# A change to a kernel

A Trainium2 kernel in Tile. Each change is traced through the code before it is run; then its result is given, and at the end why.

## The inputs

From the reference program:

~~~python
kernel_name = 'mk_conv_preact_d2_conv_nhwc128_a2a4be'
~~~

The reference program's inputs, by name, type and shape:

~~~text
x: float32 [1, 256, 256, 128]
L0_conv_ln_scale: float32 [128]
L0_conv_ln_bias: float32 [128]
L0_conv_Wq: float32 [128, 128]
L0_conv_Wk: float32 [128, 128]
L0_conv_Wv: float32 [128, 128]
L0_conv_Wb: float32 [128, 4]
L0_conv_Wg: float32 [128, 128]
L0_conv_Wo: float32 [128, 128]
L1_conv_w_in: float32 [512, 128]
L1_conv_conv_w: float32 [256, 1, 3, 3]
L1_conv_conv_b: float32 [256]
L1_conv_x_proj_w: float32 [4, 40, 256]
L1_conv_dt_w: float32 [4, 256, 8]
L1_conv_dt_b: float32 [4, 256]
L1_conv_A_logs: float32 [1024, 16]
L1_conv_Ds: float32 [1024]
L1_conv_ln_w: float32 [256]
L1_conv_ln_b: float32 [256]
L1_conv_w_out: float32 [128, 256]
~~~

## The kernel

This version passes the check below. Parts that the changes do not touch are left out, as marked.

~~~python
import math
from contextlib import ExitStack
import numpy as np
import concourse.bass as bass
import concourse.tile as tile
from concourse import mybir
from concourse._compat import with_exitstack
F32 = mybir.dt.float32
AF = mybir.ActivationFunctionType
ALU = mybir.AluOpType
AX = mybir.AxisListType
PSUM = bass.MemoryType.PSUM
ds = bass.ds
P = 128
N = 256
NT = N * N
C = 128
H, HD = 4, 32
DI = 256
NH = DI // P
DS = 16
DR = 8
KD = 4
RC = DR + DS
T = 512
BLK = 2048
NB = NT // BLK
SPB = BLK // T
EPS = 1e-5
def bcast(ap, axis, shape):
    return ap.unsqueeze(axis).to_broadcast(shape)
class Consts:
    pass
def load_consts(tc, pool, io):
    nc = tc.nc
    c = Consts()
    c.ident = pool.tile([P, P], F32, name="ident")
    nc.sync.dma_start(out=c.ident, in_=io["c_ident"])
    c.group = pool.tile([P, P], F32, name="group")
    nc.sync.dma_start(out=c.group, in_=io["c_group"])
    c.eps = pool.tile([P, 1], F32, name="eps")
    nc.vector.memset(c.eps, EPS)
    c.gn1 = pool.tile([P, 2], F32, name="gn1")
    c.gn2 = pool.tile([P, 2], F32, name="gn2")
    return c
def finish_group_stats(tc, pool, psum, c, stats, gn):
    nc = tc.nc
    mv = pool.tile([P, 2], F32, name="mv")
    nc.vector.bn_aggr(mv, stats)
    ps = psum.tile([P, 2], F32, name="gps")
    nc.tensor.matmul(ps[:, 0:1], c.group, mv[:, 0:1], start=True, stop=True)
    nc.vector.tensor_copy(gn[:, 0:1], ps[:, 0:1])
    d = pool.tile([P, 1], F32, name="d")
    nc.vector.tensor_tensor(d, mv[:, 0:1], gn[:, 0:1], ALU.subtract)
    t = pool.tile([P, 1], F32, name="t")
    nc.vector.scalar_tensor_tensor(t, d, d, mv[:, 1:2], ALU.mult, ALU.add)
    ps2 = psum.tile([P, 2], F32, name="gps")
    nc.tensor.matmul(ps2[:, 0:1], c.group, t, start=True, stop=True)
    sd = pool.tile([P, 1], F32, name="sd")
    nc.scalar.activation(sd, ps2[:, 0:1], AF.Sqrt, bias=c.eps)
    nc.vector.reciprocal(gn[:, 1:2], sd)
def group_stats(tc, io, c):
    nc = tc.nc
    x = io["x"].rearrange("b h w c -> (b h w) c")
    with tc.tile_pool(name="a_sb", bufs=3) as sb, tc.tile_pool(name="a_st", bufs=1) as one, tc.tile_pool(
        name="a_ps", bufs=3, space=PSUM
    ) as psum, tc.tile_pool(name="a_ps1", bufs=1, space=PSUM) as psum1:
        stats = one.tile([P, NT // T, 6], F32, name="stats")
        for b in range(NB):
            xb = sb.tile([P, BLK // P, C], F32, name="xb")
            nc.sync.dma_start(out=xb, in_=x[b * BLK : (b + 1) * BLK, :].rearrange("(j p) c -> p j c", p=P))
            xt = sb.tile([P, BLK], F32, name="xt")
            for s in range(SPB):
                ps = psum.tile([P, T], F32, name="ps")
# ... lines 75 to 80 left out
def pair_norm(tc, io, c):
    nc = tc.nc
    with tc.tile_pool(name="b_w", bufs=1) as wp, tc.tile_pool(name="b_io", bufs=3) as iop, tc.tile_pool(
        name="b_sb", bufs=3
    ) as sb, tc.tile_pool(name="b_cen", bufs=4, space=PSUM) as pcen, tc.tile_pool(
        name="b_ps", bufs=2, space=PSUM
    ) as psum:
        center = wp.tile([P, P], F32, name="center")
        nc.sync.dma_start(out=center, in_=io["c_center"])
        mean = wp.tile([P, P], F32, name="mean")
        nc.sync.dma_start(out=mean, in_=io["c_mean"])
        wb = wp.tile([P, H], F32, name="wb")
        nc.sync.dma_start(out=wb, in_=io["Wb"])
        lns = wp.tile([P, 2], F32, name="lns")
# ... lines 95 to 97 left out
        off = psum.tile([P, T], F32, name="var")
        nc.tensor.matmul(off[:, 0:1], center, c.gn1[:, 0:1], start=True, stop=True)
        cb = wp.tile([P, 1], F32, name="cb")
# ... lines 101 to 103 left out
        def load(b):
            if b < NB:
                xts[b] = iop.tile([P, BLK], F32, name="xt")
                nc.sync.dma_start(out=xts[b], in_=io["xT"][:, b * BLK : (b + 1) * BLK])
        def part(i):
            return i // SPB, slice(i % SPB * T, (i % SPB + 1) * T)
        def centered(i):
            b, cs = part(i)
            if i % SPB == 0:
                load(b + 2)
            cens[i] = pcen.tile([P, T], F32, name="cen")
            nc.tensor.matmul(cens[i], center, xts[b][:, cs], start=True, stop=True)
            sqs[i] = sb.tile([P, T], F32, name="sq")
            nc.scalar.activation(sqs[i], cens[i], AF.Square, bias=cb)
        def deviation(i):
            var = psum.tile([P, T], F32, name="var")
            nc.tensor.matmul(var, mean, sqs.pop(i), start=True, stop=True)
            rs = rss[i] = sb.tile([P, T], F32, name="rs")
            nc.scalar.activation(rs, var, AF.Ln, bias=c.eps)
            nc.scalar.activation(rs, rs, AF.Exp, scale=-0.5)
        def scaled(i):
            b, cs = part(i)
            if i % SPB == 0:
                zns[b] = iop.tile([P, BLK], F32, name="zn")
                bis[b] = iop.tile([H, BLK], F32, name="bi")
            zr = sb.tile([P, T], F32, name="zr")
            nc.vector.scalar_tensor_tensor(zr, cens.pop(i), cb, rss.pop(i), ALU.add, ALU.mult)
            nc.gpsimd.tensor_scalar(zns[b][:, cs], zr, lns[:, 0:1], lns[:, 1:2], ALU.mult, ALU.add)
        def biased(i):
            b, cs = part(i)
            pb = psum.tile([P, T], F32, name="pb")
            nc.tensor.matmul(pb[0:H, :], wb, zns[b][:, cs], start=True, stop=True)
            nc.vector.tensor_copy(bis[b][:, cs], pb[0:H, :])
            if i % SPB == SPB - 1:
                nc.sync.dma_start(out=io["znT"][:, b * BLK : (b + 1) * BLK], in_=zns.pop(b))
                nc.sync.dma_start(out=io["bias"][:, b * BLK : (b + 1) * BLK], in_=bis.pop(b))
# ... lines 140 to 148 left out
def attention(tc, io, c):
    nc = tc.nc
    NJ = N // P
    GB = 4
    RB = BLK // N
    with tc.tile_pool(name="c_w", bufs=1) as wp, tc.tile_pool(name="c_io", bufs=2) as iop, tc.tile_pool(
        name="c_sb", bufs=2
    ) as sb, tc.tile_pool(name="c_a", bufs=4) as ap, tc.tile_pool(
        name="c_pj", bufs=1, space=PSUM
    ) as pj, tc.tile_pool(name="c_sc", bufs=2, space=PSUM) as pscore, tc.tile_pool(
        name="c_tp", bufs=2, space=PSUM
    ) as ptr, tc.tile_pool(name="c_o", bufs=1, space=PSUM) as po:
        w = {}
        for name in ("Wq", "Wk", "Wv", "Wg", "Wo"):
            w[name] = wp.tile([P, P], F32, name=name)
            nc.sync.dma_start(out=w[name], in_=io[name])
        bias = wp.tile([P, NJ, H, N], F32, name="bias")
# ... lines 166 to 171 left out
        with tc.For_i(0, NB // GB, 1, name="rows") as it:
            zts, xts, gates, x1s, sts, qkvs, ats, gos, ans = {}, {}, {}, {}, {}, {}, {}, {}, {}
            def block(g):
                zts[g] = iop.tile([P, BLK], F32, name="zt")
                nc.sync.dma_start(out=zts[g], in_=io["znT"][:, ds(it * (GB * BLK) + g * BLK, BLK)])
                xts[g] = iop.tile([P, BLK], F32, name="xt")
                nc.sync.dma_start(out=xts[g], in_=io["xT"][:, ds(it * (GB * BLK) + g * BLK, BLK)])
                gates[g] = iop.tile([P, BLK], F32, name="gate")
                for s in range(SPB):
                    cs = slice(s * T, (s + 1) * T)
                    pg = pj.tile([P, T], F32, name="pj")
                    nc.tensor.matmul(pg, w["Wg"], zts[g][:, cs], start=True, stop=True)
                    nc.scalar.activation(gates[g][:, cs], pg, AF.Sigmoid)
                x1s[g] = iop.tile([P, BLK], F32, name="x1")
                sts[g] = iop.tile([P, SPB, 6], F32, name="st")
            def project(g, s):
                zt = zts[g]
                cs = slice(s * T, (s + 1) * T)
                pq = pj.tile([P, T], F32, name="pj")
                nc.tensor.matmul(pq, w["Wq"], zt[:, cs], start=True, stop=True)
                qs = sb.tile([P, T], F32, name="qs")
                nc.scalar.activation(qs, pq, AF.Copy, scale=1.0 / math.sqrt(HD))
                pk = pj.tile([P, T], F32, name="pj")
                nc.tensor.matmul(pk, w["Wk"], zt[:, cs], start=True, stop=True)
                kt = sb.tile([P, T], F32, name="kt")
                nc.vector.tensor_copy(kt, pk)
                pv = pj.tile([P, T // P, P], F32, name="pj")
                for m in range(T // P):
                    nc.tensor.matmul(
                        pv[:, m, :], zt[:, s * T + m * P : s * T + (m + 1) * P], w["Wv"], start=True, stop=True
                    )
                v = sb.tile([P, T // P, P], F32, name="v")
                nc.vector.tensor_copy(v, pv)
                qkvs[g, s] = qs, kt, v
            def scores(g, s, r):
                qs, kt, _ = qkvs[g, s]
                sc = [ap.tile([P, H, N], F32, name="sc") for _ in range(NJ)]
                nm = [ap.tile([P, H], F32, name="nm") for _ in range(NJ)]
                for hh in range(H // 2):
                    ps = pscore.tile([P, 2, T], F32, name="ps")
# ... lines 212 to 235 left out
                for jt in range(NJ):
                    ex = ap.tile([P, H, N], F32, name="ex")
                    sm = ap.tile([P, H], F32, name="sm")
# ... lines 239 to 247 left out
                    rs = ap.tile([P, H], F32, name="rs")
                    nc.vector.reciprocal(rs, sm)
                    an = ap.tile([P, H, N], F32, name="an")
                    nc.gpsimd.tensor_tensor(an, ex, bcast(rs, 2, [P, H, N]), ALU.mult)
                    ans[g, s, r].append(an)
            def turn(g, s, r):
                at = sb.tile([P, H, NJ, N], F32, name="at")
                for jt, an in enumerate(ans.pop((g, s, r))):
                    for hh in range(H // 2):
                        tp = ptr.tile([P, 2, NJ, P], F32, name="tp")
# ... lines 258 to 268 left out
            def values(at, go, g, s, r):
                v = qkvs[g, s][2]
                pso = po.tile([P, N], F32, name="pso")
                for h in range(H):
                    hs = slice(h * HD, (h + 1) * HD)
                    for k in range(NJ):
                        nc.tensor.matmul(
                            pso[hs, :], v[:, r * NJ + k, hs], at[:, h, k, :], start=(k == 0), stop=(k == NJ - 1)
                        )
                g0 = s * T + r * N
                nc.vector.tensor_tensor(go[:, r * N : (r + 1) * N], pso, gates[g][:, g0 : g0 + N], ALU.mult)
            def residual(go, g, s):
                cs = slice(s * T, (s + 1) * T)
                pw = pj.tile([P, T], F32, name="pj")
                nc.tensor.matmul(pw, w["Wo"], go, start=True, stop=True)
                nc.vector.tensor_tensor(x1s[g][:, cs], pw, xts[g][:, cs], ALU.add)
                nc.vector.bn_stats(sts[g][:, s, :], x1s[g][:, cs])
            rows = [(g, s, r) for g in range(GB) for s in range(SPB) for r in range(T // N)]
            def begin(g, s, r):
                if s == 0 and r == 0:
                    block(g)
                if r == 0:
                    project(g, s)
                scores(g, s, r)
            begin(*rows[0])
            for n, (g, s, r) in enumerate(rows):
                if n + 1 < len(rows):
                    begin(*rows[n + 1])
                if r == 0:
                    gos[g, s] = sb.tile([P, T], F32, name="go")
                at = turn(g, s, r)
                values(at, gos[g, s], g, s, r)
                if r == T // N - 1:
                    residual(gos.pop((g, s)), g, s)
                    if s == SPB - 1:
                        nc.sync.dma_start(out=io["x1T"][:, ds(it * (GB * BLK) + g * BLK, BLK)], in_=x1s[g])
                        nc.sync.dma_start(
                            out=io["stats2"][:, ds(it * (GB * SPB * 6) + g * SPB * 6, SPB * 6)],
                            in_=sts[g].rearrange("p a b -> p (a b)"),
                        )
    with tc.tile_pool(name="c_st", bufs=1) as one, tc.tile_pool(name="c_ps", bufs=1, space=PSUM) as psum1:
        stats = one.tile([P, NT // T * 6], F32, name="stats")
        nc.sync.dma_start(out=stats, in_=io["stats2"])
        finish_group_stats(tc, one, psum1, c, stats, c.gn2)
def conv(tc, io, c):
    nc = tc.nc
    R = 8
    RT = R * N
    QJ = T // P
    corners = (0, 2, 6, 8)
    others = (1, 3, 4, 5, 7)
    with tc.tile_pool(name="d_w", bufs=1) as wp, tc.tile_pool(name="d_in", bufs=2) as inp, tc.tile_pool(
        name="d_sb", bufs=2
    ) as sb, tc.tile_pool(name="d_out", bufs=2) as op, tc.tile_pool(name="d_ps", bufs=3, space=PSUM) as psum, tc.tile_pool(
        name="d_pd", bufs=1, space=PSUM
    ) as pdp:
        win = wp.tile([P, DI], F32, name="win")
        nc.sync.dma_start(out=win, in_=io["w_inT"][:, 0:DI])
        w4 = wp.tile([P, 4, DI], F32, name="w4")
        for x, t in enumerate(corners):
            nc.sync.dma_start(out=w4[:, x, :], in_=io["conv_wT"][t].partition_broadcast(P))
        nc.vector.tensor_tensor(w4, w4, bcast(win, 1, [P, 4, DI]), ALU.mult)
        cw = wp.tile([P, 9, NH], F32, name="cw")
        nc.sync.dma_start(out=cw, in_=io["conv_wT"].rearrange("t (h p) -> p t h", p=P))
        cb = wp.tile([P, NH], F32, name="cb")
        nc.sync.dma_start(out=cb, in_=io["conv_b"].rearrange("(h p) -> p h", p=P))
        xpc = wp.tile([P, NH, KD * RC], F32, name="xpc")
        nc.sync.dma_start(out=xpc, in_=io["x_proj_c"].rearrange("(h p) r -> p h r", p=P))
        xpb = wp.tile([P, NH, KD * DS], F32, name="xpb")
        nc.sync.dma_start(out=xpb, in_=io["x_proj_b"].rearrange("(h p) r -> p h r", p=P))
        dsk = wp.tile([P, KD, DI], F32, name="dsk")
        nc.sync.dma_start(out=dsk.rearrange("p k d -> p (k d)"), in_=io["Ds"].partition_broadcast(P))
        sk = wp.tile([P, DI], F32, name="sk")
        nc.vector.tensor_reduce(sk, dsk.rearrange("p k d -> p d k"), AX.X, ALU.add)
        for b in range(N // R):
            toks = slice(b * RT, (b + 1) * RT)
            lo, hi = max(b * R - 1, 0), min(b * R + R + 1, N)
            off = lo - (b * R - 1)
            raw = inp.tile([P, R + 2, N], F32, name="raw")
            rows = hi - lo
            nc.sync.dma_start(
                out=raw[:, off : off + rows, :].rearrange("p r w -> p (r w)"), in_=io["x1T"][:, lo * N : hi * N]
            )
            pad = inp.tile([P, R + 2, N + 2], F32, name="pad")
            nc.gpsimd.memset(pad[:, :, 0:1], 0.0)
            nc.gpsimd.memset(pad[:, :, N + 1 : N + 2], 0.0)
            if off:
                nc.gpsimd.memset(pad[:, 0, :], 0.0)
            if off + rows < R + 2:
                nc.gpsimd.memset(pad[:, R + 1, :], 0.0)
            nc.vector.tensor_scalar(
                pad[:, off : off + rows, 1 : N + 1],
                raw[:, off : off + rows, :],
                c.gn2[:, 0:1],
                c.gn2[:, 1:2],
                ALU.subtract,
                ALU.mult,
            )
            rr = T // N
            xi = inp.tile([P, NH, R + 2, N + 2], F32, name="xi")
            nc.gpsimd.memset(xi[:, :, :, 0:1], 0.0)
            nc.gpsimd.memset(xi[:, :, :, N + 1 : N + 2], 0.0)
            for r in range(0, R + 2, rr):
                for h in range(NH):
                    rows = min(rr, R + 2 - r)
                    pi = psum.tile([P, T], F32, name="ps").rearrange("p (r w) -> p r w", w=N)[:, 0:rows, :]
                    nc.tensor.matmul(
                        pi, win[:, h * P : (h + 1) * P], pad[:, r : r + rows, 1 : N + 1], start=True, stop=True
                    )
                    nc.scalar.copy(xi[:, h, r : r + rows, 1 : N + 1], pi)
            xk = op.tile([P, RT // P, DI], F32, name="xk")
            y0 = op.tile([P, RT // P, DI], F32, name="y0")
            bk = op.tile([P, KD, RT // P, DS], F32, name="bk")
            dc = op.tile([P, RT], F32, name="dc")
            for q in range(RT // T):
                qs = slice(q * QJ, (q + 1) * QJ)
                xc = sb.tile([P, NH, T], F32, name="xc")
                for h in range(NH):
                    ps = psum.tile([P, T], F32, name="ps")
                    for x, t in enumerate(corners):
                        dy, dx = divmod(t, 3)
                        nc.tensor.matmul(
                            ps.rearrange("p (r w) -> p r w", w=N),
                            w4[:, x, h * P : (h + 1) * P],
                            pad[:, q * rr + dy : q * rr + dy + rr, dx : dx + N],
                            start=(x == 0),
                            stop=(x == len(corners) - 1),
                        )
                    acc = sb.tile([P, T], F32, name="acc")
                    for x, t in enumerate(others):
                        dy, dx = divmod(t, 3)
                        nc.vector.scalar_tensor_tensor(
                            acc.rearrange("p (r w) -> p r w", w=N),
                            xi[:, h, q * rr + dy : q * rr + dy + rr, dx : dx + N],
                            cw[:, t, h : h + 1],
                            (acc if x else ps).rearrange("p (r w) -> p r w", w=N),
                            ALU.mult,
                            ALU.add,
                        )
                    sg = sb.tile([P, T], F32, name="sg")
                    nc.scalar.activation(sg, acc, AF.Sigmoid, bias=cb[:, h : h + 1])
                    nc.vector.scalar_tensor_tensor(xc[:, h, :], acc, cb[:, h : h + 1], sg, ALU.add, ALU.mult)
                pd = pdp.tile([P, T], F32, name="pd")
                for h in range(NH):
                    nc.tensor.matmul(
                        pd[0 : KD * RC, :], xpc[:, h, :], xc[:, h, :], start=(h == 0), stop=(h == NH - 1)
                    )
                nc.scalar.copy(dc[0 : KD * RC, q * T : (q + 1) * T], pd[0 : KD * RC, :])
                pb = pdp.tile([P, QJ, KD * DS], F32, name="pb")
                for j in range(QJ):
                    for h in range(NH):
                        nc.tensor.matmul(
                            pb[:, j, :], xc[:, h, j * P : (j + 1) * P], xpb[:, h, :], start=(h == 0), stop=(h == NH - 1)
                        )
                nc.vector.tensor_copy(bk[:, :, qs, :].rearrange("p k j n -> p j k n"), pb.rearrange("p j (k n) -> p j k n", n=DS))
                pt = pdp.tile([P, QJ, DI], F32, name="pt")
                for j in range(QJ):
                    for h in range(NH):
                        nc.tensor.transpose(pt[:, j, h * P : (h + 1) * P], xc[:, h, j * P : (j + 1) * P], c.ident)
                nc.scalar.copy(xk[:, qs, :], pt)
                nc.vector.tensor_tensor(y0[:, qs, :], pt, bcast(sk, 1, [P, QJ, DI]), ALU.mult)
            nc.scalar.dma_start(out=io["xk"][toks, :].rearrange("(j p) c -> p j c", p=P), in_=xk)
            nc.scalar.dma_start(out=io["y"][toks, :].rearrange("(j p) c -> p j c", p=P), in_=y0)
            nc.scalar.dma_start(out=io["dc1"][:, toks], in_=dc[0 : KD // 2 * RC, :])
            nc.scalar.dma_start(out=io["dc0"][:, toks], in_=dc[KD // 2 * RC : KD * RC, :])
            for k in range(KD):
                nc.scalar.dma_start(out=io["bk"][k, toks, :].rearrange("(j p) n -> p j n", p=P), in_=bk[:, k])
def swap(tc, io, src, dst):
    nc = tc.nc
    B = 128
    Q = 16
    PR = KD // 2 * RC
    s = io[src].rearrange("p (i h w) -> i p h w", h=B, w=N)
    d = io[dst].rearrange("p (w i h) -> i p w h", i=N // B, h=B)
    with tc.tile_pool(name=f"s_{dst}", bufs=1) as sb:
        for j in range(N // B):
            a = sb.tile([P, B, B], F32, name="a")
            for i in range(N // B):
                for q in range(0, B, B // 4):
                    nc.sync.dma_start(
                        out=a[i * PR : (i + 1) * PR, q : q + B // 4, :],
                        in_=s[i, :, q : q + B // 4, j * B : (j + 1) * B],
                    )
            o = sb.tile([P, B, B], F32, name="o")
            for n, q in enumerate(range(0, B, Q)):
                to, of = o[0 : N // B * PR, q : q + Q, :], a[0 : N // B * PR, :, q : q + Q].rearrange("p h w -> p w h")
                if n % 2:
                    nc.scalar.copy(to, of)
                else:
                    nc.vector.tensor_copy(to, of)
                for i in range(N // B):
                    nc.scalar.dma_start(
                        out=d[i, :, j * B + q : j * B + q + Q, :], in_=o[i * PR : (i + 1) * PR, q : q + Q, :]
                    )
def turned(nc, c, out, in_, start, stop):
    nc.tensor.matmul(out, in_, c.ident, is_transpose=True, start=start, stop=stop, skip_group_check=True)
def scans(tc, io, c):
    nc = tc.nc
    TB = 1024
    NJ = TB // P
    LAG = 3
    HS = 6
    DA = 6
    LOOP = 18 if N == 256 else 6
    PB = T // DI
    with tc.tile_pool(name="e_w", bufs=1) as wp, tc.tile_pool(name="e_1", bufs=1) as sb1, tc.tile_pool(
        name="e_2", bufs=2
    ) as sb2, tc.tile_pool(name="e_ps", bufs=1, space=PSUM) as psum:
        dtw = wp.tile([P, KD, DI], F32, name="dtw")
        nc.sync.dma_start(out=dtw[0:DR], in_=io["dt_wT"])
        nc.sync.dma_start(out=dtw[DR : DR + 1].rearrange("o k d -> o (k d)"), in_=io["dt_b"].rearrange("(o k) d -> o (k d)", o=1))
        A = wp.tile([P, KD * NH, DS], F32, name="A")
# ... lines 481 to 483 left out
        state = wp.tile([P, DS, NH], F32, name="state")
        def ring(name, n, shape, pool=wp):
            return [pool.tile(shape, F32, name=f"{name}{i}") for i in range(n)]
        DJ = NJ // 2
# ... lines 488 to 502 left out
        def mm():
            count[0] += 1
            return mms[count[0] % 2]
        class Scan:
            def __init__(self, x, k):
                self.x, self.k = x, k
                self.across = k % 2 == 1
                self.back = k >= 2
                rows = io["dcT" if self.across else "dc0"][self.back * RC : (self.back + 1) * RC, :]
                self.dt, self.C = rows[0:DR], rows[DR:RC]
        class Block:
            def __init__(self, S, b, it=0):
                self.S, self.b, self.it = S, b, it
                self.n = S.x * (NT // TB) + b
                self.delta, self.dxt, self.bt = (r[b % 2] for r in (deltas, dxts, bts))
                self.y, self.xk, self.dt = ybs[0], xks[0], dts[0]
                self.pieces = None
                self.free, self.started = set(), set()
            def where(self, unit=1):
                n = TB // unit
                if self.S.back:
                    return ds((NT - TB * (self.b + 1)) // unit - self.it * (LOOP * n), n)
                return ds(self.b * n + self.it * (LOOP * n), n)
            def rows(self, of):
                if not self.S.across:
                    return of[self.where(), :].rearrange("(j p) c -> p j c", p=P)
                of = of.rearrange("(g p w) c -> p g w c", p=P, w=N)
                return of[:, :, self.where(N), :].rearrange("p g w c -> p g (w c)")
            def slot(self, j):
                G, W = N // P, TB // N
                return (j % G) * W + j // G if self.S.across else j
            def as_rows(self, tile):
                return tile.rearrange("p (g w) c -> p g (w c)", g=N // P) if self.S.across else tile
            def in_order(self, tile, i, n):
                G, W = N // P, TB // N
                if self.S.across:
                    return tile.rearrange("p (g w) c -> p w g c", g=G)[:, i * W // n : (i + 1) * W // n]
                return tile[:, i * NJ // n : (i + 1) * NJ // n, :].rearrange("p (w g) c -> p w g c", g=G)
            def load(self):
                nc.sync.dma_start(out=self.dt[0:DR, :], in_=self.S.dt[:, self.where()])
            def load_tokens(self):
                nc.sync.dma_start(out=self.as_rows(self.bt), in_=self.rows(io["bk"][self.S.k]))
                nc.sync.dma_start(out=self.as_rows(self.xk), in_=self.rows(io["xk"]))
            def advance(self, now, after):
                if self.pieces is None:
                    self.pieces = begin(self)
                while self.pieces and self.pieces[0][:2] <= (now, after):
                    _, _, f, *args = self.pieces.pop(0)
                    f(*args)
        def begin(B):
            k = B.S.k
            B.pu, B.e = {}, None
            def rate(h):
                if B.e is None:
                    B.e = sb1.tile([P, NH, TB], F32, name="e")
                pu = B.pu[h] = mm()
                for q in range(0, TB, T):
                    nc.tensor.matmul(
                        pu[:, q : q + T],
                        dtw[0 : DR + 1, k, h * P : (h + 1) * P],
                        B.dt[0 : DR + 1, q : q + T],
                        start=True,
                        stop=True,
                    )
            def size(h):
                nc.scalar.activation(B.e[:, h, :], B.pu[h], AF.Abs)
            def exp():
                nc.scalar.activation(B.e, B.e, AF.Exp, scale=-1.0)
            def log():
                B.lw = sb1.tile([P, NH, TB], F32, name="lw")
                nc.scalar.activation(B.lw, B.e, AF.Ln, bias=1.0)
            def one_plus():
                B.w = sb1.tile([P, NH, TB], F32, name="w")
                nc.scalar.activation(B.w, B.e, AF.Identity, bias=1.0)
            def rest():
                nc.scalar.activation(B.w, B.w, AF.Identity, scale=-1.0, bias=1.0)
            def less(h):
                nc.gpsimd.tensor_tensor(B.lw[:, h, :], B.lw[:, h, :], B.w[:, h, :], ALU.add)
            def log1p(h):
                nc.gpsimd.tensor_tensor(B.lw[:, h, :], B.lw[:, h, :], B.e[:, h, :], ALU.add)
            def softplus(h):
                nc.vector.scalar_tensor_tensor(B.delta[:, h, :], B.pu[h], 0.0, B.lw[:, h, :], ALU.max, ALU.add)
            def turn_rate(i):
                B.pt = mm().rearrange("p (j d) -> p j d", d=DI)
                for j in range(NJ // 2):
                    for h in range(NH):
                        at = (i * NJ // 2 + j) * P
                        nc.tensor.transpose(B.pt[:, j, h * P : (h + 1) * P], B.delta[:, h, at : at + P], c.ident)
            def times_x(i):
                G = N // P
                nc.vector.tensor_tensor(
                    B.dxt[:, i * NJ // 2 : (i + 1) * NJ // 2, :].rearrange("p (w g) c -> p w g c", g=G),
                    B.pt.rearrange("p (w g) c -> p w g c", g=G),
                    B.in_order(B.xk, i, 2),
                    ALU.mult,
                )
# ... lines 599 to 620 left out
        def fetch(B, m):
            nc.sync.dma_start(out=ccs[m % 4], in_=B.S.C[m : m + 1, B.where()].partition_broadcast(P))
        def scale(B, m, h):
            dg, bu = dgs[m % 4], bus[m % 4]
            for j in range(h * DJ // 2, (h + 1) * DJ // 2):
                nc.scalar.activation(dg[:, j, :], c.ident, AF.Copy, scale=B.bt[:, B.slot(j), m : m + 1])
                at = B.slot(DJ + j)
                nc.scalar.activation(bu[:, j, :], B.dxt[:, DJ + j, :], AF.Copy, scale=B.bt[:, at, m : m + 1])
        def decay(B, m, h):
            da = das[((B.n * DS + m) * NH + h) % DA]
            nc.scalar.activation(da, B.delta[:, h, :], AF.Exp, scale=A[:, B.S.k * NH + h, m : m + 1])
        def turn(B, m, h):
            d1 = B.d1 = mm()
            dg, bu = dgs[m % 4], bus[m % 4]
            hc = slice(h * P, (h + 1) * P)
            for j in range(DJ):
                nc.tensor.matmul(d1[:, j * P : (j + 1) * P], B.dxt[:, j, hc], dg[:, j, :], start=True, stop=True)
            for j in range(DJ, NJ):
                nc.tensor.transpose(d1[:, j * P : (j + 1) * P], bu[:, j - DJ, hc], c.ident)
            d1s.append(d1)
        d1s = []
        def recur(B, m, h):
            hs = hss[(B.n * DS + m) % HS]
            o, d0, d1 = hs[:, h, :], das[((B.n * DS + m) * NH + h) % DA], d1s.pop(0)
            if B.S.back:
                o, d0, d1 = o[:, ::-1], d0[:, ::-1], d1[:, ::-1]
            nc.vector.tensor_tensor_scan(o, d0, d1, state[:, m, h : h + 1], ALU.mult, ALU.add)
            last = 0 if B.S.back else TB - 1
            nc.vector.tensor_copy(state[:, m, h : h + 1], hs[:, h, last : last + 1])
            nc.gpsimd.tensor_tensor(hs[:, h, :], hs[:, h, :], ccs[m % 4], ALU.mult)
        waiting = []
        def collect(B, m, h, j):
            g, r = divmod(B.slot(j), PB)
            first = m == 0 and h == 0 and g not in B.started
            turned(
                nc,
                c,
                pys[g][:, r, h * P : (h + 1) * P],
                hss[(B.n * DS + m) % HS][:, h, j * P : (j + 1) * P],
                first,
                m == DS - 1,
            )
            B.started.add(g)
        def collect_some(most):
            for x in list(waiting):
                if most == 0:
                    break
                B, _, _, j = x
                if B.slot(j) // PB in B.free:
                    waiting.remove(x)
                    collect(*x)
                    most -= 1
        def evict(B, after, part):
            n = NJ // PB // 2
            for g in range(part * n, (part + 1) * n):
                to = B.y[:, g * PB : (g + 1) * PB, :]
                nc.vector.tensor_tensor(to, to, pys[g], ALU.add)
                if after:
                    after.free.add(g)
            if part == 1:
                nc.sync.dma_start(out=B.rows(io["y"]), in_=B.as_rows(B.y))
        U = NH * DS
        share = {6: 0, 7: 8, 8: 0, 18: 3, 20: 3, 22: 5, 24: 5}
        def body(blocks, before, after):
# ... lines 685 to 690 left out
            def at(u):
                x, s = divmod(u, U)
                return (at_hand[x], *divmod(s, NH)) if x in at_hand else None
            def do(f, u):
                if at(u):
                    f(*at(u))
# ... lines 697 to 709 left out
            for x, B in enumerate(blocks):
                nxt = at_hand.get(x + 1)
                for s in range(U):
# ... lines 713 to 724 left out
                    if at(u - LAG * NH):
                        waiting.extend((*at(u - LAG * NH), j) for j in range(NJ))
                    collect_some(len(waiting) if s == LAG * NH - 1 else share.get(s, 10))
                    if x - 1 in at_hand and s in (6, 8):
                        evict(at_hand[x - 1], B, (s - 6) // 2)
# ... lines 730 to 737 left out
            if not after:
                waiting.extend((*at(u), j) for u in range(own * U - LAG * NH, own * U) for j in range(NJ))
                collect_some(len(waiting))
                for part in range(2):
                    evict(blocks[-1], None, part)
# ... lines 743 to 745 left out
        first = (n - passes * LOOP) // 4 * 2
# ... lines 747 to 765 left out
def output(tc, io, c):
    nc = tc.nc
    out = io["out"].rearrange("b h w c -> (b h w) c")
    TB = 1024
    NJ = TB // P
    QJ = T // P
    with tc.tile_pool(name="f_w", bufs=1) as wp, tc.tile_pool(name="f_in", bufs=3) as inp, tc.tile_pool(
        name="f_sb", bufs=2
    ) as sb, tc.tile_pool(name="f_ps", bufs=2, space=PSUM) as psum, tc.tile_pool(
        name="f_po", bufs=1, space=PSUM
    ) as po:
        wz = wp.tile([P, DI], F32, name="wz")
        nc.sync.dma_start(out=wz, in_=io["w_inT"][:, DI : 2 * DI])
        wo = wp.tile([P, NH, C], F32, name="wo")
        nc.sync.dma_start(out=wo, in_=io["w_outT"].rearrange("(h p) c -> p h c", p=P))
        ln = wp.tile([P, 2, NH], F32, name="ln")
        nc.sync.dma_start(out=ln[:, 0, :], in_=io["ln_w"].rearrange("(h p) -> p h", p=P))
        nc.sync.dma_start(out=ln[:, 1, :], in_=io["ln_b"].rearrange("(h p) -> p h", p=P))
        for b in range(NT // TB):
            cols = slice(b * TB, (b + 1) * TB)
            xt = inp.tile([P, TB], F32, name="xt")
            nc.sync.dma_start(out=xt, in_=io["x1T"][:, cols])
            y = inp.tile([P, NJ, DI], F32, name="y")
            nc.sync.dma_start(out=y, in_=io["y"][cols, :].rearrange("(j p) c -> p j c", p=P))
            xn = sb.tile([P, TB], F32, name="xn")
            nc.vector.tensor_scalar(xn, xt, c.gn2[:, 0:1], c.gn2[:, 1:2], ALU.subtract, ALU.mult)
            st = sb.tile([P, NJ, 6], F32, name="st")
            mv = sb.tile([P, NJ, 2], F32, name="mv")
# ... lines 794 to 796 left out
            sd = sb.tile([P, NJ], F32, name="sd")
            nc.scalar.activation(sd, mv[:, :, 1], AF.Sqrt, bias=c.eps)
            rs = sb.tile([P, NJ], F32, name="rs")
# ... lines 800 to 802 left out
            ot = sb.tile([P, NJ, C], F32, name="ot")
            for s in range(TB // T):
                cs = slice(s * T, (s + 1) * T)
                yz = sb.tile([P, NH, T], F32, name="yz")
                z = sb.tile([P, NH, T], F32, name="z")
                for h in range(NH):
                    pz = psum.tile([P, T], F32, name="pz")
                    nc.tensor.matmul(pz, wz[:, h * P : (h + 1) * P], xn[:, cs], start=True, stop=True)
                    nc.scalar.activation(z[:, h, :], pz, AF.Silu)
                    pt = psum.tile([P, QJ, P], F32, name="pt")
# ... lines 813 to 818 left out
                pw = po.tile([P, T], F32, name="pw")
                for h in range(NH):
                    nc.tensor.matmul(pw, wo[:, h, :], yz[:, h, :], start=(h == 0), stop=(h == NH - 1))
                r = sb.tile([P, T], F32, name="r")
                nc.vector.tensor_tensor(r, pw, xt[:, cs], ALU.add)
                pr = po.tile([P, QJ, C], F32, name="pr")
# ... lines 825 to 828 left out
SCRATCH = {
# ... lines 830 to 842 left out
def build(ctx: ExitStack, tc: tile.TileContext, io):
    const = ctx.enter_context(tc.tile_pool(name="const", bufs=1))
    c = load_consts(tc, const, io)
    group_stats(tc, io, c)
    pair_norm(tc, io, c)
    attention(tc, io, c)
    conv(tc, io, c)
    swap(tc, io, "dc1", "dcT")
    scans(tc, io, c)
    output(tc, io, c)
def shape_constants():
    f = np.float32
    eye = np.eye(P, dtype=f)
    return {
        "c_ident": eye,
        "c_group": np.kron(np.eye(32, dtype=f), np.full((4, 4), 0.25, f)),
        "c_center": eye - np.full((P, P), 1.0 / P, f),
        "c_mean": np.full((P, P), 1.0 / P, f),
    }
# ... lines 862 to 875 left out
def kernel(**inputs):
# ... lines 877 to 879 left out
    arrays, io = {}, {}
    for name, a in {**layout({k: np.asarray(v) for k, v in inputs.items()}), **shape_constants()}.items():
        arrays[f"in_{name}"] = a
        io[name] = nc.dram_tensor(f"in_{name}", a.shape, mybir.dt.from_np(a.dtype), kind="ExternalInput").ap()
    for name, shape in SCRATCH.items():
        io[name] = nc.dram_tensor(f"mid_{name}", shape, F32, kind="Internal").ap()
    io["out"] = nc.dram_tensor("out_0", (1, N, N, C), F32, kind="ExternalOutput").ap()
# ... lines 887 to 891 left out
~~~

## The check

Each version is built for the chip and then run in the instruction-level simulator with its race detector on. The run must end, and the outputs must be finite and agree with the reference within bounds. A version can fail by a data race, a semaphore race, a deadlock, NaN or inf, wrong values, a read of memory that it has not written, or a refusal by the build. The simulator fills memory that was never written with NaN and refuses most reads of bytes that still belong to an earlier tile. Tile gives a tile its slot at its first write; tiles of one tag take their slots in the order in which the code first writes them, while other ready work may be reordered; a deadlock over slots is found when the kernel is built. The race detector takes semaphore waits and drains, with what follows from them, as order. Queue order serves between TensorE's matmuls and transposes, except in the row-tile case below; on another engine it does not order a compute instruction's write after an earlier compute instruction's read, whatever the distance. It also counts as data races, when nothing orders them, two engines on one PSUM bank and 32-partition quadrant, reads included; two matmuls from different row tiles of one tiling mode into one bank and quadrant; and two Pool instructions in which different Q7 cores both read or both write the same 16 partitions, the cores being counted from each operand's start partition. A wait on an engine's compute instruction covers its earlier compute instructions. Most reads of SBUF or PSUM bytes last written under another tensor's name are refused, padding included.

## Change 1, to the kernel above

~~~diff
--- before.py
+++ after.py
@@ -315,19 +315,25 @@
     R = 8
     RT = R * N
     QJ = T // P
-    corners = (0, 2, 6, 8)
-    others = (1, 3, 4, 5, 7)
-    with tc.tile_pool(name="d_w", bufs=1) as wp, tc.tile_pool(name="d_in", bufs=2) as inp, tc.tile_pool(
-        name="d_sb", bufs=2
-    ) as sb, tc.tile_pool(name="d_out", bufs=2) as op, tc.tile_pool(name="d_ps", bufs=3, space=PSUM) as psum, tc.tile_pool(
+    QB = RT // T
+    rr = T // N
+    K = NT // T
+    fused = (0, 8)
+    scaled = (2, 6, 1, 7)
+    others = (3, 4, 5)
+    with tc.tile_pool(name="d_w", bufs=1) as wp, tc.tile_pool(name="d_raw", bufs=1) as rawp, tc.tile_pool(
+        name="d_in", bufs=2
+    ) as inp, tc.tile_pool(name="d_sb", bufs=3) as sb, tc.tile_pool(name="d_pr", bufs=6) as prp, tc.tile_pool(
+        name="d_out", bufs=2
+    ) as op, tc.tile_pool(name="d_ps", bufs=3, space=PSUM) as psum, tc.tile_pool(
         name="d_pd", bufs=1, space=PSUM
     ) as pdp:
         win = wp.tile([P, DI], F32, name="win")
         nc.sync.dma_start(out=win, in_=io["w_inT"][:, 0:DI])
-        w4 = wp.tile([P, 4, DI], F32, name="w4")
-        for x, t in enumerate(corners):
-            nc.sync.dma_start(out=w4[:, x, :], in_=io["conv_wT"][t].partition_broadcast(P))
-        nc.vector.tensor_tensor(w4, w4, bcast(win, 1, [P, 4, DI]), ALU.mult)
+        w2 = wp.tile([P, len(fused), DI], F32, name="w2")
+        for x, t in enumerate(fused):
+            nc.sync.dma_start(out=w2[:, x, :], in_=io["conv_wT"][t].partition_broadcast(P))
+        nc.vector.tensor_tensor(w2, w2, bcast(win, 1, [P, len(fused), DI]), ALU.mult)
         cw = wp.tile([P, 9, NH], F32, name="cw")
         nc.sync.dma_start(out=cw, in_=io["conv_wT"].rearrange("t (h p) -> p t h", p=P))
         cb = wp.tile([P, NH], F32, name="cb")
@@ -340,99 +346,195 @@
         nc.sync.dma_start(out=dsk.rearrange("p k d -> p (k d)"), in_=io["Ds"].partition_broadcast(P))
         sk = wp.tile([P, DI], F32, name="sk")
         nc.vector.tensor_reduce(sk, dsk.rearrange("p k d -> p d k"), AX.X, ALU.add)
-        for b in range(N // R):
-            toks = slice(b * RT, (b + 1) * RT)
+        raws, pads, xis, bks, dcs = {}, {}, {}, {}, {}
+        pss, acc2s, prods, sgs, xcs, pds, pbs, pts, accs = {}, {}, {}, {}, {}, {}, {}, {}, {}
+        halves = range(NH)
+        def lines(ap):
+            return ap.rearrange("p (r w) -> p r w", w=N)
+        def extent(b):
             lo, hi = max(b * R - 1, 0), min(b * R + R + 1, N)
-            off = lo - (b * R - 1)
-            raw = inp.tile([P, R + 2, N], F32, name="raw")
-            rows = hi - lo
-            nc.sync.dma_start(
-                out=raw[:, off : off + rows, :].rearrange("p r w -> p (r w)"), in_=io["x1T"][:, lo * N : hi * N]
+            return lo, hi, lo - (b * R - 1)
+        def load(b):
+            if 0 <= b < N // R:
+                lo, hi, off = extent(b)
+                raws[b] = rawp.tile([P, R + 2, N], F32, name="raw")
+                nc.sync.dma_start(
+                    out=raws[b][:, off : off + hi - lo, :].rearrange("p r w -> p (r w)"),
+                    in_=io["x1T"][:, lo * N : hi * N],
+                )
+        def framed(b):
+            if 0 <= b < N // R:
+                lo, hi, off = extent(b)
+                rows = hi - lo
+                pad = pads[b] = inp.tile([P, R + 2, N + 2], F32, name="pad")
+                nc.gpsimd.memset(pad[:, :, 0:1], 0.0)
+                nc.gpsimd.memset(pad[:, :, N + 1 : N + 2], 0.0)
+                if off:
+                    nc.gpsimd.memset(pad[:, 0, :], 0.0)
+                if off + rows < R + 2:
+                    nc.gpsimd.memset(pad[:, R + 1, :], 0.0)
+                nc.vector.tensor_scalar(
+                    pad[:, off : off + rows, 1 : N + 1],
+                    raws.pop(b)[:, off : off + rows, :],
+                    c.gn2[:, 0:1],
+                    c.gn2[:, 1:2],
+                    ALU.subtract,
+                    ALU.mult,
+                )
+                xi = xis[b] = inp.tile([P, NH, R + 2, N + 2], F32, name="xi")
+                nc.gpsimd.memset(xi[:, :, :, 0:1], 0.0)
+                nc.gpsimd.memset(xi[:, :, :, N + 1 : N + 2], 0.0)
+        parts = [(r, h) for r in range(0, R + 2, rr) for h in halves]
+        def project(b, n):
+            r, h = parts[n]
+            rows = min(rr, R + 2 - r)
+            pi = lines(pdp.tile([P, T], F32, name="pi"))[:, 0:rows, :]
+            nc.tensor.matmul(
+                pi, win[:, h * P : (h + 1) * P], pads[b][:, r : r + rows, 1 : N + 1], start=True, stop=True
             )
-            pad = inp.tile([P, R + 2, N + 2], F32, name="pad")
-            nc.gpsimd.memset(pad[:, :, 0:1], 0.0)
-            nc.gpsimd.memset(pad[:, :, N + 1 : N + 2], 0.0)
-            if off:
-                nc.gpsimd.memset(pad[:, 0, :], 0.0)
-            if off + rows < R + 2:
-                nc.gpsimd.memset(pad[:, R + 1, :], 0.0)
-            nc.vector.tensor_scalar(
-                pad[:, off : off + rows, 1 : N + 1],
-                raw[:, off : off + rows, :],
-                c.gn2[:, 0:1],
-                c.gn2[:, 1:2],
-                ALU.subtract,
-                ALU.mult,
+            nc.scalar.copy(xis[b][:, h, r : r + rows, 1 : N + 1], pi)
+        def shifted(frame, u, t):
+            dy, dx = divmod(t, 3)
+            r = u % QB * rr + dy
+            return frame[..., r : r + rr, dx : dx + N]
+        def corners(u, h):
+            ps = pss[u, h] = psum.tile([P, T], F32, name="ps")
+            for x, t in enumerate(fused):
+                nc.tensor.matmul(
+                    lines(ps),
+                    w2[:, x, h * P : (h + 1) * P],
+                    shifted(pads[u // QB], u, t),
+                    start=(x == 0),
+                    stop=(x == len(fused) - 1),
+                )
+        def products(u, h):
+            xi = xis[u // QB][:, h]
+            prods[u, h] = []
+            for t in scaled[1:]:
+                pr = prp.tile([P, T], F32, name="pr")
+                nc.scalar.activation(lines(pr), shifted(xi, u, t), AF.Copy, scale=cw[:, t, h : h + 1])
+                prods[u, h].append(pr)
+        def sums(u, h):
+            xi = xis[u // QB][:, h]
+            t = scaled[0]
+            acc2 = acc2s[u, h] = sb.tile([P, T], F32, name="acc2")
+            nc.gpsimd.tensor_scalar(lines(acc2), shifted(xi, u, t), cw[:, t, h : h + 1], None, ALU.mult)
+            for pr in prods.pop((u, h)):
+                nc.gpsimd.tensor_tensor(acc2, acc2, pr, ALU.add)
+        def taps(u, h):
+            xi = xis[u // QB][:, h]
+            acc = accs[u, h] = sb.tile([P, T], F32, name="acc")
+            nc.vector.tensor_tensor(acc, pss.pop((u, h)), acc2s.pop((u, h)), ALU.add)
+            for t in others:
+                nc.vector.scalar_tensor_tensor(
+                    lines(acc), shifted(xi, u, t), cw[:, t, h : h + 1], lines(acc), ALU.mult, ALU.add
+                )
+        def sigmoid(u, h):
+            sgs[u, h] = sb.tile([P, T], F32, name="sg")
+            nc.scalar.activation(sgs[u, h], accs[u, h], AF.Sigmoid, bias=cb[:, h : h + 1])
+        def silu(u, h):
+            if h == 0:
+                xcs[u] = sb.tile([P, NH, T], F32, name="xc")
+            nc.vector.scalar_tensor_tensor(
+                xcs[u][:, h, :], accs.pop((u, h)), cb[:, h : h + 1], sgs.pop((u, h)), ALU.add, ALU.mult
             )
-            rr = T // N
-            xi = inp.tile([P, NH, R + 2, N + 2], F32, name="xi")
-            nc.gpsimd.memset(xi[:, :, :, 0:1], 0.0)
-            nc.gpsimd.memset(xi[:, :, :, N + 1 : N + 2], 0.0)
-            for r in range(0, R + 2, rr):
-                for h in range(NH):
-                    rows = min(rr, R + 2 - r)
-                    pi = psum.tile([P, T], F32, name="ps").rearrange("p (r w) -> p r w", w=N)[:, 0:rows, :]
+        def rates(u):
+            pd = pds[u] = pdp.tile([P, T], F32, name="pd")
+            for h in halves:
+                nc.tensor.matmul(
+                    pd[0 : KD * RC, :], xpc[:, h, :], xcs[u][:, h, :], start=(h == 0), stop=(h == NH - 1)
+                )
+        def bs(u):
+            pb = pbs[u] = pdp.tile([P, QJ, KD * DS], F32, name="pb")
+            for j in range(QJ):
+                for h in halves:
                     nc.tensor.matmul(
-                        pi, win[:, h * P : (h + 1) * P], pad[:, r : r + rows, 1 : N + 1], start=True, stop=True
+                        pb[:, j, :],
+                        xcs[u][:, h, j * P : (j + 1) * P],
+                        xpb[:, h, :],
+                        start=(h == 0),
+                        stop=(h == NH - 1),
                     )
-                    nc.scalar.copy(xi[:, h, r : r + rows, 1 : N + 1], pi)
-            xk = op.tile([P, RT // P, DI], F32, name="xk")
-            y0 = op.tile([P, RT // P, DI], F32, name="y0")
-            bk = op.tile([P, KD, RT // P, DS], F32, name="bk")
-            dc = op.tile([P, RT], F32, name="dc")
-            for q in range(RT // T):
-                qs = slice(q * QJ, (q + 1) * QJ)
-                xc = sb.tile([P, NH, T], F32, name="xc")
-                for h in range(NH):
-                    ps = psum.tile([P, T], F32, name="ps")
-                    for x, t in enumerate(corners):
-                        dy, dx = divmod(t, 3)
-                        nc.tensor.matmul(
-                            ps.rearrange("p (r w) -> p r w", w=N),
-                            w4[:, x, h * P : (h + 1) * P],
-                            pad[:, q * rr + dy : q * rr + dy + rr, dx : dx + N],
-                            start=(x == 0),
-                            stop=(x == len(corners) - 1),
-                        )
-                    acc = sb.tile([P, T], F32, name="acc")
-                    for x, t in enumerate(others):
-                        dy, dx = divmod(t, 3)
-                        nc.vector.scalar_tensor_tensor(
-                            acc.rearrange("p (r w) -> p r w", w=N),
-                            xi[:, h, q * rr + dy : q * rr + dy + rr, dx : dx + N],
-                            cw[:, t, h : h + 1],
-                            (acc if x else ps).rearrange("p (r w) -> p r w", w=N),
-                            ALU.mult,
-                            ALU.add,
-                        )
-                    sg = sb.tile([P, T], F32, name="sg")
-                    nc.scalar.activation(sg, acc, AF.Sigmoid, bias=cb[:, h : h + 1])
-                    nc.vector.scalar_tensor_tensor(xc[:, h, :], acc, cb[:, h : h + 1], sg, ALU.add, ALU.mult)
-                pd = pdp.tile([P, T], F32, name="pd")
-                for h in range(NH):
-                    nc.tensor.matmul(
-                        pd[0 : KD * RC, :], xpc[:, h, :], xc[:, h, :], start=(h == 0), stop=(h == NH - 1)
-                    )
-                nc.scalar.copy(dc[0 : KD * RC, q * T : (q + 1) * T], pd[0 : KD * RC, :])
-                pb = pdp.tile([P, QJ, KD * DS], F32, name="pb")
-                for j in range(QJ):
-                    for h in range(NH):
-                        nc.tensor.matmul(
-                            pb[:, j, :], xc[:, h, j * P : (j + 1) * P], xpb[:, h, :], start=(h == 0), stop=(h == NH - 1)
-                        )
-                nc.vector.tensor_copy(bk[:, :, qs, :].rearrange("p k j n -> p j k n"), pb.rearrange("p j (k n) -> p j k n", n=DS))
-                pt = pdp.tile([P, QJ, DI], F32, name="pt")
-                for j in range(QJ):
-                    for h in range(NH):
-                        nc.tensor.transpose(pt[:, j, h * P : (h + 1) * P], xc[:, h, j * P : (j + 1) * P], c.ident)
-                nc.scalar.copy(xk[:, qs, :], pt)
-                nc.vector.tensor_tensor(y0[:, qs, :], pt, bcast(sk, 1, [P, QJ, DI]), ALU.mult)
-            nc.scalar.dma_start(out=io["xk"][toks, :].rearrange("(j p) c -> p j c", p=P), in_=xk)
-            nc.scalar.dma_start(out=io["y"][toks, :].rearrange("(j p) c -> p j c", p=P), in_=y0)
-            nc.scalar.dma_start(out=io["dc1"][:, toks], in_=dc[0 : KD // 2 * RC, :])
-            nc.scalar.dma_start(out=io["dc0"][:, toks], in_=dc[KD // 2 * RC : KD * RC, :])
-            for k in range(KD):
-                nc.scalar.dma_start(out=io["bk"][k, toks, :].rearrange("(j p) n -> p j n", p=P), in_=bk[:, k])
+        def turned(u):
+            pt = pts[u] = pdp.tile([P, QJ, DI], F32, name="pt")
+            xc = xcs.pop(u)
+            for j in range(QJ):
+                for h in halves:
+                    nc.tensor.transpose(pt[:, j, h * P : (h + 1) * P], xc[:, h, j * P : (j + 1) * P], c.ident)
+        def save_rates(u):
+            b, q = divmod(u, QB)
+            if q == 0:
+                dcs[b] = op.tile([P, RT], F32, name="dc")
+            nc.scalar.copy(dcs[b][0 : KD * RC, q * T : (q + 1) * T], pds.pop(u)[0 : KD * RC, :])
+            if q == QB - 1:
+                toks = slice(b * RT, (b + 1) * RT)
+                dc = dcs.pop(b)
+                nc.sync.dma_start(out=io["dc1"][:, toks], in_=dc[0 : KD // 2 * RC, :])
+                nc.sync.dma_start(out=io["dc0"][:, toks], in_=dc[KD // 2 * RC : KD * RC, :])
+        def save_bs(u):
+            b, q = divmod(u, QB)
+            if q == 0:
+                bks[b] = op.tile([P, KD, RT // P, DS], F32, name="bk")
+            nc.scalar.copy(
+                bks[b][:, :, q * QJ : (q + 1) * QJ, :].rearrange("p k j n -> p j k n"),
+                pbs.pop(u).rearrange("p j (k n) -> p j k n", n=DS),
+            )
+            if q == QB - 1:
+                toks = slice(b * RT, (b + 1) * RT)
+                bk = bks.pop(b)
+                for k in range(KD):
+                    nc.sync.dma_start(out=io["bk"][k, toks, :].rearrange("(j p) n -> p j n", p=P), in_=bk[:, k])
+        def save_tokens(u):
+            xk = op.tile([P, QJ, DI], F32, name="xk")
+            nc.scalar.copy(xk, pts[u])
+            nc.sync.dma_start(out=io["xk"][u * T : (u + 1) * T, :].rearrange("(j p) c -> p j c", p=P), in_=xk)
+        def save_skip(u):
+            y0 = op.tile([P, QJ, DI], F32, name="y0")
+            nc.vector.tensor_tensor(y0, pts.pop(u), bcast(sk, 1, [P, QJ, DI]), ALU.mult)
+            nc.sync.dma_start(out=io["y"][u * T : (u + 1) * T, :].rearrange("(j p) c -> p j c", p=P), in_=y0)
+        def when(step, u, *rest):
+            if 0 <= u < K:
+                step(u, *rest)
+        with tc.manual_schedule():
+            load(0)
+            framed(0)
+            load(1)
+            for n in range(len(parts)):
+                project(0, n)
+            share = [[]] + [parts[i :: QB - 1] for i in range(QB - 1)]
+            first = [sum(len(x) for x in share[:i]) for i in range(QB)]
+            for u in range(-1, K + 2):
+                b, q = divmod(u + 1, QB)
+                todo = list(range(first[q], first[q] + len(share[q]))) if u + 1 < K and b + 1 < N // R else []
+                def some(n=1):
+                    for _ in range(n):
+                        if todo:
+                            project(b + 1, todo.pop(0))
+                when(products, u + 1, 0)
+                when(corners, u + 1, 0)
+                when(sums, u + 1, 0)
+                when(save_rates, u - 2)
+                when(taps, u, 0)
+                some()
+                when(sigmoid, u, 0)
+                when(silu, u - 1, NH - 1)
+                when(corners, u + 1, 1)
+                when(save_bs, u - 2)
+                when(save_tokens, u - 2)
+                when(save_skip, u - 2)
+                some()
+                when(products, u + 1, 1)
+                when(sums, u + 1, 1)
+                when(taps, u, 1)
+                when(rates, u - 1)
+                some(9)
+                when(silu, u, 0)
+                when(sigmoid, u, 1)
+                when(bs, u - 1)
+                when(turned, u - 1)
+                if q == 0:
+                    framed(b + 1)
+                    load(b + 2)
 def swap(tc, io, src, dst):
     nc = tc.nc
     B = 128
~~~

### Trace

**1. The hunks.**
- Hunk 1: adds `QB`=4, `rr`=2, `K`=128 and tap sets `fused` (0,8), `scaled` (2,6,1,7), `others` (3,4,5). `raw` moves to `d_raw` (bufs 1), `d_sb` grows to bufs 3, `d_pr` (bufs 6) is new, `w4` becomes `w2` [P,2,256].
- Hunk 2, step functions: new tags `pi` (PSUM, `d_pd`), `pr`, `acc2`; GpSimd sums four taps; the `bk` copy moves to ScalarE; `xk` and `y0` shrink to [P,4,256]; all stores move to `nc.sync`.
- Hunk 2, driver: a pipelined loop, `u` from -1 to 129, under `tc.manual_schedule()`.

**2. PSUM space.** `ps` takes 3 banks. `d_pd` holds `pi` 2048 B (1 bank), `pd` (1), `pb` 4·64·4 = 1024 B (1), `pt` 4096 B (2). The Trainium skill, "PSUM — Partial Sum Buffer", gives 8 banks of 2 KiB per partition. The total is 3+5 = 8, an exact fit.

**3. SBUF space per partition.** `d_w` about 9.5 KiB; `raw` 10240 B; `pad` 10320 and `xi` 20640, twice, 61920 B; `d_sb` (2+2+2+4)·3 = 30 KiB; `pr` 12 KiB; `d_out` (8+4+4+4)·2 = 40 KiB; constants about 1 KiB. That is roughly 163 KiB against about 208 usable.

**4. Are all nine taps summed once?** The three sets are disjoint and cover 0 to 8. `corners` accumulates taps 0 and 8 with `start=(x == 0)`, using `w2`, which is `win` times the tap weight. `sums` writes tap 2 into `acc2` and adds the `pr` tiles of taps 6, 1, 7. `taps` forms `ps + acc2` and adds 3, 4, 5. Taps 2 and 6 now read `xi` with dx=2 (columns 2..257) and dx=0 (columns 0..255); columns 0 and 257 are zeroed by the two `xi` memsets in `framed`. Border rows of `xi` are `win` applied to a zero row of `pad`, hence zero. The largest row start is 3·2+2 = 8, rows 8..9 of 10. The sum equals the old one up to fp32 order.

**5. Edges of `extent`.** b=0: lo 0, hi 9, off 1; row 0 of `pad` is memset, `raw` rows 1..9 are loaded and read. b=5: lo 39, hi 49, off 0, ten rows. b=31: lo 247, hi 256, off 0, rows 9 < 10, so row 9 is memset and only `raw` rows 0..8 are read. Reads of `raw` match its loads.

**6. Is `xi[b+1]` complete before it is read?** `parts` has 5·2 = 10 entries. The `share` lengths are 0, 4, 3, 3 and `first` is [0,0,4,7], so `todo` is empty, 0..3, 4..6, 7..9 for q = 0..3. The entries of `share` are interleaved but only their lengths are used. `some()`, `some()`, `some(9)` drain every list. `framed(1)` runs at the end of u=-1; projections of block 1 run at u=0,1,2; its first reader `products(4, 0)` runs at u=3. For block 31: framed at u=119, projected at u=120..122, read from u=123. At u≥123, `b + 1 < N // R` is false and `framed(32)`, `load(33)` fall to their guards. Block 0 is projected in the prologue. Every read follows its writes.

**7. Can a slot wait point at a later instruction?** Each tag is counted at its first write in a middle trip u.
- `ps` (3): `corners(u+1,0)` joins (u,0), (u,1): three live. `taps(u, 0)` reads the first before `corners(u+1,1)` asks; three again.
- `acc2` (3): the same pattern; `sums(u+1,1)` joins (u,1), (u+1,0), with (u,0) already consumed by `taps(u, 0)`.
- `pr` (6): three per call, consumed by the `sums` that follows.
- `acc` (3): `taps(u,0)` beside (u-1,1); `silu(u-1,1)` ends that one before `taps(u,1)`. Two live.
- `sg` (3): `sigmoid(u,0)` beside (u-1,1); two live.
- `xc` (3): `silu(u,0)` opens `xcs[u]` while `xcs[u-1]` awaits `bs` and `turned`; two live.
- `pd`, `pb`, `pt` (1 each): `save_rates`, `save_bs`, `save_tokens`, `save_skip` of u-2 stand above `rates`, `bs`, `turned` of u-1.
- `pi` (1): its `nc.scalar.copy` follows the matmul directly.
- `dc`, `bk`, `xk`, `y0` (2): each tile's stores are issued before the next tile of the tag is written.
All waits point backwards in program order.

**8. The two-slot frames.** `framed(b+1)` needs the slots of block b-1, at u = 4b-1. `pads[b-1]` was last read by `corners(4b-1, 1)` at u = 4b-2. `xis[b-1]` is last read by `when(taps, u, 1)` in this very trip, for u = 4b-1; `silu` and `sigmoid` do not touch it. `if q == 0: framed(b + 1)` is placed at the bottom of the trip, below that read, so the GpSimd memsets wait on an earlier VectorE instruction. `raw` with one slot: `load(b + 2)` follows `framed(b + 1)`, whose `tensor_scalar` is the sole reader. No cycle forms.

**9. Dictionary order, first and last trips.** u=-1: products, corners, sums of (0,0) and (0,1). u=0: `taps(0,·)`, `silu(0,0)`, `sigmoid(0,1)`. u=1: `silu(0,1)` precedes `rates(0)`, so both halves of `xc` are written. u=2: saves of 0. u=127: `products(128)` is guarded off. u=128: `silu(127,1)`, `rates`, `bs`, `turned` of 127. u=129: saves of 127, q=3, so `dc` and `bk` of block 31 are stored. `save_tokens` reads `pts[u]` before `save_skip` pops it. All 128 tiles are saved.

**10. Operand legality.** GpSimd touches `pad`, `xi`, `cw`, `pr`, `acc2`, all SBUF from partition 0, so each Q7 core stays on its own 16 partitions. `tensor_tensor(acc, ps, acc2)` has one PSUM input, the most the same skill page allows VectorE. `activation` with `AF.Copy` takes a [P,1] fp32 scale from SBUF. The ScalarE `bk` copy has three free dims (4, 4, 16) on both sides, partitions from dim 0. The printed lines do not define `manual_schedule`, `...` indexing of an access pattern, or `tensor_scalar` with `None` as second scalar; of the last two the Trainium skill does not say.

**11. PSUM sharing and groups.** ScalarE and VectorE both read `pt`; it is one pool tile, and Tile serialises two engines on a bank of one tile. `ps`, `pi`, `pd`, `pb` each have one reader and their own bank. In `pb` the group for j finishes at h=1 before the next `start` clears the bank's bits, so no partial sum is lost. All matmuls contract over 128 partitions: no row tiles.

**12. Removed and moved work.** No hand-written semaphore leaves with the old loop. The stores cover the same DRAM: `xk` and `y` rows u·512..(u+1)·512 with the same `(j p)` layout, `dc0`, `dc1`, `bk` per block. The in-place chains on `acc2` and `acc` are tile accesses that Tile orders with waits. The local `turned` shadows the module function only inside `conv`.

**13. Weighing.** No fault follows from the printed lines: space fits, taps are complete, reads follow writes, slot waits point backwards. The riskiest new access is the memset of the new `xi` into the slot that `taps(u, 1)` reads in the same trip, closed by `framed(b + 1)` standing at the end of the trip. The residual risk is a build refusal of a form named in step 10. The version is expected to pass.

Verdict before the run: it passes the check (chance of passing: 82 in 100).

### Result

The version passed the check. It also gave the right result on a Trainium2 chip.

## Why change 1 passed

A near version deadlocked:

~~~text
DeadlockException: Deadlock detected!
Tile xi_6569 (needed by I-6570, InstMemset from kernel.py::385) is waiting for a slot of tag 'xi' (without tag= or offset=, a tile's tag is its name) of pool 'd_in' (bufs=2); all of that tag's slots are held by xi_6277, xi_6316.
Tile pi_6610 (needed by I-6611, InstMatmult from kernel.py::392) is waiting for a slot of tag 'pi' (without tag= or offset=, a tile's tag is its name) of pool 'd_pd' (bufs=1); all of that tag's slots are held by pi_6594.
If the tiles on a line above must be live at the same time, raise bufs= for their tag or give some of them another tag.
  line 991, in kernel: with tile.TileContext(nc) as tc:
~~~

From that version to this one:

~~~diff
--- before.py
+++ after.py
@@ -502,7 +502,5 @@
             for n in range(len(parts)):
                 project(0, n)
-            framed(1)
-            load(2)
-            share = [parts[i::QB] for i in range(QB)]
+            share = [[]] + [parts[i :: QB - 1] for i in range(QB - 1)]
             first = [sum(len(x) for x in share[:i]) for i in range(QB)]
             for u in range(-1, K + 2):
@@ -535,7 +533,7 @@
                 when(bs, u - 1)
                 when(turned, u - 1)
-                if q == QB - 1 and u >= 0:
-                    framed(b + 2)
-                    load(b + 3)
+                if q == 0:
+                    framed(b + 1)
+                    load(b + 2)
 def swap(tc, io, src, dst):
     nc = tc.nc
~~~

The tight place is tag `xi` in `d_in` (bufs=2). The rule comes from the message and the check's description, not a skill page: a tile takes its slot at its first write and waits while all slots of its tag are held.

Here `if q == 0: framed(b + 1)` ends trip u = 4b-1, below `when(taps, u, 1)`, the last read of `xis[b-1]`. `share = [[]] + ...` leaves that trip without projections, so nothing writes the new `xi` earlier.

The near version ran one trip ahead. `if q == QB - 1 and u >= 0: framed(b + 2)` first fires at u=2, while `taps(3, 0)` and `taps(3, 1)` at u=3 still read block 0. The memset xi_6569 waits on xi_6277 and xi_6316, likely blocks 0 and 1. With `parts[i::QB]`, trip u=3 already projects 3 parts into that tile. The first `nc.scalar.copy` cannot run, so pi_6594 keeps the single `pi` slot and pi_6610 waits.

The message does not print the closing edge. Likely `save_tokens` queues behind that copy on ScalarE, `save_skip` waits for it over `pt`, and `taps(3, 1)` stands behind `save_skip` on VectorE, so block 0 is never released.

The trace in hindsight. Step 8 decided it: it found the last read of `xis[b-1]` in trip u = 4b-1 and `framed(b + 1)` placed below it. Step 6 supported it with the empty share at q=0, recounted as lengths 0, 4, 3, 3 and `first` [0,0,4,7].

Step 10 left `manual_schedule`, `...` indexing and the `None` scalar open; the build accepted all three. Step 11 rested on Tile serialising the two readers of `pt`, and step 12 on Tile ordering the in-place chains, neither printed in the kernel; the race detector reported nothing, and the chip run gave the right result.

To carry over. When a Tile loop is software-pipelined under `tc.manual_schedule()`, find for each tag the trip of the old tile's last read and check that the first write needing its slot stands after it in program order. Recheck this whenever a prefetch such as `framed` moves by a trip.
